# A change to a kernel

A Trainium2 kernel in raw Bass. Each change is traced through the code before it is run; then its result is given, and at the end why.

## The inputs

From the reference program:

~~~python
kernel_name = 'mk_xattn_seq_d1_seqx_r4_2f63df'
_drawn_inputs = setup_inputs
def setup_inputs(seed: int=0):
    np.random.seed(seed)
    _w = jnp.asarray
    def _rec_inputs():
        import jax
        import jax.numpy as jnp
        _rk = jax.random.key(seed)
        x = -0.0003929 + 0.9999 * jax.random.normal(jax.random.fold_in(_rk, 1), (8, 512, 256), jnp.float32)
        _lenS = 512 - jax.random.randint(jax.random.fold_in(_rk, 7), (8,), 0, max(1, 512 // 4) + 1, jnp.int32)
        _lenS2 = 512 - jax.random.randint(jax.random.fold_in(_rk, 8), (8,), 0, max(1, 512 // 4) + 1, jnp.int32)
        _ctx_1024P = jax.random.normal(jax.random.fold_in(_rk, 11), (8, 16, 256), jnp.float32)
        _ctx_1024c = jax.random.dirichlet(jax.random.fold_in(_rk, 511), 0.3 * jnp.ones((16,), jnp.float32), (8, 512))
        _ctx_1024t = jnp.einsum('bsk,bkd->bsd', _ctx_1024c, _ctx_1024P)
        _ctx_1024t = _ctx_1024t * jax.lax.rsqrt(jnp.mean(jnp.square(_ctx_1024t)) + 1e-12) * 0.953939
        ctx_1024 = 0.000227908 + 0.99994 * (_ctx_1024t + 0.3 * jax.random.normal(jax.random.fold_in(_rk, 611), (8, 512, 256), jnp.float32))
        itok_BxS_0_255 = jax.random.randint(jax.random.fold_in(_rk, 12), (8, 512), 0, 64, jnp.int32)
        return (x, ctx_1024, itok_BxS_0_255)
    x, ctx_1024, itok_BxS_0_255 = _rec_inputs()
    def _L0_xattn_setup():
        import jax, jax.numpy as jnp
        import numpy as np
        import math
        EPS_RMS = 1.1920929e-07
        EPS_DEN = 1e-06
        def rmsnorm(x, gamma):
            ms = jnp.mean(x * x, axis=-1, keepdims=True)
            return x * jax.lax.rsqrt(ms + EPS_RMS) * gamma
        key = jax.random.key(seed)
        ks = jax.random.split(key, 8)
        B, T, K, D = (4, 1024, 64, 256)
        x_tokens = jax.random.normal(ks[0], (B, T, D), dtype=jnp.float32)
        ctx = jax.random.normal(ks[1], (B, K, D), dtype=jnp.float32)
        idx = jnp.sort(jax.random.randint(ks[2], (B, T), 0, K), axis=-1)
        s = 1.0 / math.sqrt(D)
        Wq = jax.random.normal(ks[3], (D, D), dtype=jnp.float32) * s
        Wk = jax.random.normal(ks[4], (D, D), dtype=jnp.float32) * s
        Wv = jax.random.normal(ks[5], (D, D), dtype=jnp.float32) * s
        Wo = jax.random.normal(ks[6], (D, D), dtype=jnp.float32) * s
        return {'x_tokens': x_tokens, 'ctx': ctx, 'ctx_index_per_token': idx, 'gamma_q': jnp.ones((D,), jnp.float32), 'gamma_kv': jnp.ones((D,), jnp.float32), 'Wq': Wq, 'Wk': Wk, 'Wv': Wv, 'Wo': Wo}
    _L0_xattn_all = _L0_xattn_setup()
    _L0_xattn_in = {k: v for k, v in _L0_xattn_all.items() if k in ('gamma_q', 'gamma_kv', 'Wq', 'Wk', 'Wv', 'Wo')}
    del _L0_xattn_all
    return {'x': x, 'ctx_1024': ctx_1024, 'itok_BxS_0_255': itok_BxS_0_255, 'L0_xattn_gamma_q': _L0_xattn_in['gamma_q'], 'L0_xattn_gamma_kv': _L0_xattn_in['gamma_kv'], 'L0_xattn_Wq': _L0_xattn_in['Wq'], 'L0_xattn_Wk': _L0_xattn_in['Wk'], 'L0_xattn_Wv': _L0_xattn_in['Wv'], 'L0_xattn_Wo': _L0_xattn_in['Wo']}
def setup_inputs(seed=0):
    import zlib
    import numpy as np
    out = dict(_drawn_inputs(seed))
    spreads = {'L0_xattn_gamma_q': (1.0, 0.2), 'L0_xattn_gamma_kv': (1.0, 0.2)}
    factors = {}
    for name, (base, spread) in spreads.items():
        noise = np.random.default_rng([zlib.crc32(name.encode()), seed]).standard_normal(out[name].shape)
        drawn = base * np.exp(spread * noise) if base else spread * noise
        out[name] = jnp.asarray(drawn.astype(out[name].dtype))
    for name, factor in factors.items():
        out[name] = (out[name] * factor).astype(out[name].dtype)
    return out
~~~

## The kernel

This version passes the check below. Parts that the changes do not touch are left out, as marked.

~~~python
from contextlib import ExitStack
import concourse.bass as bass
from concourse import mybir
F32 = mybir.dt.float32
F32R = mybir.dt.float32r
I32 = mybir.dt.int32
ALU = mybir.AluOpType
ACT = mybir.ActivationFunctionType
AX = mybir.AxisListType
B, S, D, H = 8, 512, 256, 16
HD = D // H
P = 128
KC = D // P
TPB = S // P
NT = B * TPB
NP = NT // 2
WIN = 3
BLK = 64
ROWS = BLK + WIN - 1
NBLK = S // BLK + 2
# ... lines 21 to 24 left out
AHEAD = 2
# ... lines 26 to 28 left out
BLOCKS = list(range(-1, NBLK - 1))
# ... lines 30 to 39 left out
    for sem, n in waits:
        eng.wait_ge(sem, n)
def over_batches(eng, body, alone=1):
    for b in range(alone):
        body(b)
    with eng.Fori(alone, B - AHEAD) as b:
        body(b)
    for b in range(B - AHEAD, B):
        body(b)
GROUPS = ((0,), (1,), (2, 3), (4, 5), (6, 7))
EDGE = len(GROUPS)
def made_in(g):
    return {0: 1, 2: 2, 4: 3, 8: 4}.get(g)
def window_attention(nc, x_rows, x_cols, ctx_rows, ctx_cols, idx_cols, idx_all, gammas, wq, wkv, wo, out):
    with ExitStack() as stack:
        def sb(name, shape, dt=F32):
            return stack.enter_context(nc.sbuf_tensor(name, shape, dt))
        def pb(name, shape):
            return stack.enter_context(nc.psum_tensor(name, shape, F32))
        def sem(name):
            return stack.enter_context(nc.semaphore(name))
# ... lines 61 to 67 left out
        ones = sb("ones", [P, P])
# ... lines 69 to 83 left out
        col_i32 = sb("col_i32", [P, BLK], I32)
# ... lines 85 to 93 left out
        onehot = sb("onehot", [P, NBLK, P], F32R)
        onehot_near = onehot[:, 0:2 * TPB, :].rearrange("p (u i) t -> p u (i t)", u=2)
        cT = sb("cT", [P, NBLK, KC * ROWS])
        cT_two = sb("cT_two", [P, 2, KC, P], F32R)
        cT_hl = cT_two[:, :, :, :].rearrange("p x k r -> p (x k r)")[:, 0:2 * KC * ROWS].rearrange(
            "p (x k r) -> p x k r", x=2, k=KC)
        edge_hl = sb("edge_hl", [P, 2, KC, B], F32R)
        c_rows = sb("c_rows", [P, NBLK, D])
        c_sq = sb("c_sq", [ROWS, D])
        c_ss = sb("c_ss", [ROWS, NBLK])
        c_var_all = sb("c_var_all", [P, NBLK])
        c_var = c_var_all[0:ROWS, :]
        c_root_all = sb("c_root_all", [P, NBLK])
        c_root = c_root_all[0:ROWS, :]
        c_r0_all = sb("c_r0_all", [P, NBLK])
        c_r0 = c_r0_all[0:ROWS, :]
        c_r0sq = sb("c_r0sq", [ROWS, NBLK])
        c_vr_all = sb("c_vr_all", [P, NBLK])
        c_vr = c_vr_all[0:ROWS, :]
# ... lines 113 to 120 stand in the diff
        x_sq = sb("x_sq", [P, D])
        x_ss = sb("x_ss", [P, 2, 2])
        q_sb = sb("q_sb", [P, 2, 2 * D])
        prod = sb("prod", [P, 2, WIN * D])
        score = sb("score", [P, 2, 2 * WIN * H])
# ... lines 126 to 150 left out
        sq_mem = c_rows[:, :, :].rearrange("p u d -> p (u d)")
        SQ_ONE, SQ_TWO, SQ_EDGE = AHEAD * KC * ROWS, (B - AHEAD) // 2 * KC * P, KC * P
        cT_sq = sq_mem[:, 0:SQ_ONE].rearrange("p (u k r) -> p u k r", u=AHEAD, k=KC)
        two_sq = sq_mem[:, SQ_ONE:SQ_ONE + SQ_TWO].rearrange("p (n k r) -> p n k r", k=KC, r=P)
        edge_sq = sq_mem[:, SQ_ONE + SQ_TWO:SQ_ONE + SQ_TWO + SQ_EDGE].rearrange("p (k r) -> p k r", k=KC)
        k_ps = pb("k_ps", [P, 2, 512])
        v_ps = pb("v_ps", [P, 2, 512])
        q_ps = pb("q_ps", [P, 512])
        a_ps = pb("a_ps", [P, 512])
        o_ps = pb("o_ps", [P, 512])
        kv_ps = pb("kv_ps", [P, 512])
        k_win = k_ps[:, :, :].rearrange("p a b -> p (a b)")
# ... lines 163 to 169 stand in the diff
            return a_ps if g == 0 else q_ps
        def rect_ps(g):
            return scratch_bank(g)[:, 0:2 * WIN * H]
        def den_ps(g):
            return scratch_bank(g)[:, 128:128 + 2 * H].rearrange("p (t h) -> p t h", t=2)
        def inv_ps(g):
            return scratch_bank(g)[:, 192:192 + 2 * H].rearrange("p (t h) -> p t h", t=2)
        def spare_rows(n):
            at = SQ_ONE + SQ_TWO + SQ_EDGE + n * 2 * D
            return sq_mem[0:B, at:at + 2 * D].bitcast(F32R)
        edge_hi, edge_lo = spare_rows(0), spare_rows(1)
        def two_contexts(n):
            b = GROUPS[n][0]
            return cT[:, b:b + 2, :].rearrange("p h (k r) -> p h k r", k=KC)[:, :, :, 1:1 + BLK]
        def two_columns(a):
            return a.rearrange("p k (h r) -> p h k r", h=2)
        edge_columns = cT[:, 0:B, :].rearrange("p u (k r) -> p k u r", k=KC)[:, :, :, ROWS - 1]
        norm_ps = [bank[0:rows, at:at + 2 * B].rearrange("r (n u) -> r n u", n=2)
                   for bank, rows, at in ((q_ps, ROWS, 256), (o_ps, P, 256))]
# ... lines 189 to 212 left out
        rms_step = sem("rms_step")
        ctx_rms = sem("ctx_rms")
# ... lines 215 to 217 left out
        hi_ready = sem("hi_ready")
# ... lines 219 to 230 left out
        cT_squared = sem("cT_squared")
        squares_summed = sem("squares_summed")
        table_here = [sem(f"table_here{b}") for b in range(1, B)]
        rows_zeroed = sem("rows_zeroed")
        edge_high = sem("edge_high")
        edge_split = sem("edge_split")
        edge_done = sem("edge_done")
# ... lines 238 to 246 stand in the diff
        first_k_high = sem("first_k_high")
        first_k_low = sem("first_k_low")
        first_v_ready = sem("first_v_ready")
        first_v_high = sem("first_v_high")
        cols_high = sem("cols_high")
# ... lines 252 to 307 left out
        def weigh_tile(engine, i):
            return engine.tensor_tensor(
                wv_tile[:, i % 2, :].rearrange("p (a d) -> p a d", d=HD), v_tile[:, i, :].rearrange("p (a d) -> p a d", d=HD),
                w_tile[:, i, :].unsqueeze(2).to_broadcast([P, WIN * H, HD]), ALU.mult)
        def a_bank(t):
            return (a_ps, q_ps)[t % 2]
# ... lines 314 to 331 left out
        def _(sp):
# ... lines 333 to 339 left out
            sp.dma_start(cT[:, 0:AHEAD, :],
                         ctx_cols[0:AHEAD, 1].rearrange("b p k r -> p b (k r)")).then_inc(ctx_first, 16)
# ... lines 342 to 347 left out
            sp.dma_start(cT[:, AHEAD:B, :],
                         ctx_cols[AHEAD:B, 1].rearrange("b p k r -> p b (k r)")).then_inc(ctx_loaded, 16)
            sp.dma_start(wo_raw[:, :, :], wo).then_inc(wo_here, 16)
            def place_table(u, slot):
                dst = table[:, slot, :, :]
                for j in range(WIN):
                    sp.dma_start(dst[0:BLK, j, :].bitcast(F32), kv_hi[j:j + BLK, :].bitcast(F32)).then_inc(table_loaded, 16)
                sp.wait_ge(lo_ready, u + 1)
                for j in range(WIN):
                    sp.dma_start(dst[BLK:P, j, :].bitcast(F32), kv_lo[j:j + BLK, :].bitcast(F32)).then_inc(table_loaded, 16)
            def near():
# ... lines 359 to 365 left out
                def place_rows(b, n, src, half, here):
                    at = BLK * (b % 2) if n > 1 else 0
                    for j in range(WIN):
                        if n == 1:
                            to, frm = slice(half, half + BLK), slice(j, j + BLK)
                        else:
                            first, end = (1, BLK) if j == 0 else (0, BLK) if j == 1 else (0, BLK - 1)
                            to, frm = slice(half + first, half + end), slice(at + first + j - 1, at + end + j - 1)
                        sp.dma_start(table[to, b, j, :].bitcast(F32), src[frm, :].bitcast(F32)).then_inc(here, 16)
                def place_batch(b, n):
                    here = table_here[b - 1]
                    sp.wait_ge(hi_ready, n + 1)
                    place_rows(b, n, kv_hi, 0, here)
                    sp.wait_ge(lo_ready, n + 1)
                    place_rows(b, n, kv_lo, BLK, here)
                def zero_rows():
                    sp.wait_ge(spread_zero, 1)
                    for half in (0, BLK):
                        sp.dma_start(table[half:half + 1, 2:B, 0, :].bitcast(F32),
                                     spread_mv[B:2 * B - 2, :].bitcast(F32)).then_inc(rows_zeroed, 16)
                def place_edges():
                    for ready, src, half in ((edge_hi_ready, edge_hi, 0), (edge_lo_ready, edge_lo, BLK)):
                        sp.wait_ge(ready, 1)
                        sp.dma_start(table[half + BLK - 1:half + BLK, 2:B, WIN - 1, :].bitcast(F32),
# ... lines 390 to 415 left out
            def other():
# ... lines 417 to 420 left out
                def load_context(b):
                    if not is_first(b):
                        sp.wait_ge(cT_split, b * NBLK)
# ... lines 424 to 426 left out
                    if not is_first(b):
                        sp.wait_ge(ctx_squared, b * NBLK)
                    sp.dma_start(c_rows[0:ROWS, :, :], ctx_rows[b].rearrange("c r d -> r c d")).then_inc(ctx_loaded, 16)
# ... lines 430 to 436 left out
                def body(b):
                    load_index(b)
                    load_context(b)
                    for c in range(NBLK):
                        u = b * NBLK + c
                        if c == 0 and not is_first(b):
                            wait_all(sp, (v_ready, TPB * b), (hi_ready, u + 1))
                        else:
                            sp.wait_ge(hi_ready, u + 1)
# ... lines 446 to 462 left out
        def _(pool):
            nc.gpsimd.memset(ones[:, :], 1.0).then_inc(ones_ready, 1)
            nc.gpsimd.iota(row_i32[:, :], pattern=[[0, 1]], base=0, channel_multiplier=1).then_inc(row_step, 1)
            nc.gpsimd.iota(col_i32[:, :], pattern=[[1, BLK]], base=0, channel_multiplier=0).then_inc(col_ready, 1)
            nc.gpsimd.iota(batch_i32[:, :], pattern=[[-1, B]], base=P, channel_multiplier=1).then_inc(col_ready, 1)
# ... lines 468 to 479 stand in the diff
                pool.wait_ge(wo_high, 1)
                nc.gpsimd.tensor_tensor(wo_hl[:, 1, :, :], wo_raw[:, :, :], wo_hl[:, 0, :, :].bitcast(F32),
                                        ALU.subtract).then_inc(wo_split, 1)
            def near():
                def square_contexts():
                    pool.wait_ge(ctx_first, 16)
                    pool.wait_ge(ctx_loaded, 16)
                    for n in range(AHEAD, EDGE):
                        last = nc.gpsimd.tensor_tensor(two_columns(two_sq[:, n - AHEAD]), two_contexts(n), two_contexts(n),
                                                       ALU.mult)
                    last.then_inc(cT_squared, 1)
                    edges = edge_columns.unsqueeze(2).to_broadcast([P, KC, P // B, B])
                    nc.gpsimd.tensor_tensor(edge_sq[:, :, :].rearrange("p k (n u) -> p k n u", u=B), edges, edges,
                                            ALU.mult).then_inc(cT_squared, 1)
# ... lines 494 to 499 left out
                def weigh(g):
# ... lines 501 to 504 left out
                    nc.gpsimd.tensor_tensor(
                        wv[:, g % 2, :].rearrange("p (a d) -> p a d", d=HD),
                        v_sb[:, g % 2, :].rearrange("p (a d) -> p a d", d=HD),
                        w_sb[:, g % 2, :].unsqueeze(2).to_broadcast([P, 2 * WIN * H, HD]), ALU.mult).then_inc(pair_wv, 1)
                def weigh_prior(s):
# ... lines 510 to 514 left out
                    return nc.gpsimd.tensor_tensor(
                        wv[:, 0, s * n:(s + 1) * n].rearrange("p (a d) -> p a d", d=HD),
                        v_sb[:, 0, s * n:(s + 1) * n].rearrange("p (a d) -> p a d", d=HD),
                        w_sb[:, 0, s * WIN * H:(s + 1) * WIN * H].unsqueeze(2).to_broadcast([P, WIN * H, HD]), ALU.mult)
                def weigh_last():
# ... lines 520 to 523 left out
                    nc.gpsimd.tensor_tensor(
# ... lines 525 to 527 left out
                        ALU.mult).then_inc(last_wv[0], 1)
                def residual(g):
                    pool.wait_ge(pair_copied, g + 1)
                    rows = x_sb[:, 2 * g:2 * g + 2, :].rearrange("p i d -> p (i d)")
                    nc.gpsimd.tensor_tensor(rows, o_sb[:, g % 2, :], rows, ALU.add).then_inc(pair_res, 1)
# ... lines 533 to 580 left out
        def _(act):
            act.wait_ge(ones_ready, 1)
            nc.scalar.activation(c_root[0:1, 0:1], ones[0:1, 0:1], ACT.Sqrt)
# ... lines 584 to 586 left out
            def ctx_sqrt(g, slots, rows=ROWS):
                act.wait_ge(ctx_var, g + 1)
                nc.scalar.activation(c_root_all[0:rows, slots], c_var_all[0:rows, slots], ACT.Sqrt).then_inc(ctx_root, 1)
            def wkv_hi(k):
                act.wait_ge(wkv_here[k], 16)
                act.wait_ge(gamma_here, 16)
                nc.scalar.activation(wkv_hl[:, 0, k, :], wkv_raw[:, k, :], ACT.Copy,
                                     scale=gkv_sb[:, k:k + 1]).then_inc(wkv_high, 1)
            def wq_hi():
                act.wait_ge(wq_here, 16)
                for k in range(KC):
                    last = nc.scalar.activation(wq_hl[:, 0, k, :], wq_raw[:, k, :], ACT.Copy, scale=gq_sb[:, k:k + 1])
                last.then_inc(wq_high, 1)
            def near():
# ... lines 601 to 613 left out
                def edge_rows_high():
                    act.wait_ge(edge_done, 1)
                    act.wait_ge(ctx_rms, 2)
                    nc.scalar.activation(edge_hi, edge_ps, ACT.Copy, scale=c_rms_all[0:B, EDGE:EDGE + 1]).then_inc(
                        edge_hi_ready, 1)
                def context_root_square(g, slots, rows=ROWS):
                    act.wait_ge(rms_step, 4 * g + 1)
                    nc.scalar.activation(norm_ps[g][:, 0, 0:slots.stop - slots.start], c_r0_all[0:rows, slots],
                                         ACT.Square).then_inc(rms_step, 1)
                def kv_high(u):
                    act.wait_ge(kv_ready, u + 1)
                    act.wait_ge(ctx_rms, 1 if u < AHEAD else 2)
# ... lines 626 to 634 stand in the diff
                                         first_cT[:, :, j:j + BLK].unsqueeze(2).to_broadcast([P, KC, 2, BLK]),
# ... lines 636 to 642 stand in the diff
                    act.wait_ge(*((kv_ready, 1) if j == WIN - 1 else (first_v_ready, j + 1)))
                    nc.scalar.activation(table[:, 0, j, D:2 * D], first_values[j], ACT.Copy,
                                         scale=first_rms[:, j:j + 1]).then_inc(
                        hi_ready if j == WIN - 1 else first_v_high, 1)
                def columns_high(g):
                    act.wait_ge(xT_loaded[g % 2], 16 * (g // 2 + 1))
                    if g >= 2:
                        act.wait_ge(q_done, g - 1)
                    nc.scalar.activation(xT_hl[:, g % 2, 0].rearrange("p s k t -> p (s k t)"),
                                         xT[:, g % 2].rearrange("p s k t -> p (s k t)"), ACT.Copy).then_inc(cols_high, 1)
                def make_onehot(b):
                    bank = k_ps[:, 1, :] if b == 0 else kv_ps[:, :]
# ... lines 655 to 657 left out
                    nc.scalar.activation(onehot_near[:, b % 2, :], bank, ACT.Relu, bias=one_less[:, :]).then_inc(onehot_made, 1)
                def query_copy(g):
# ... lines 660 to 662 left out
                    nc.scalar.activation(q_sb[:, g % 2, :], q_ps[:, :], ACT.Copy).then_inc(pair_q, 1)
# ... lines 664 to 674 left out
                def values_copy(g, s):
# ... lines 676 to 679 left out
                    nc.scalar.activation(v_sb[:, g % 2, s * n:(s + 1) * n], v_win[:, 0:n], ACT.Copy).then_inc(tile_v_copied, 1)
                def square_tokens(g, s):
# ... lines 682 to 687 left out
                    nc.scalar.activation(x_sq[:, :], x_sb[:, t, :], ACT.Square, scale=SQ_SCALE,
# ... lines 689 to 714 left out
                def spread_columns(b):
# ... lines 716 to 718 left out
                    nc.scalar.activation(spread_st[:, b % 2, :], spread_row[:, :], ACT.Copy,
                                         scale=batch_is[:, b:b + 1]).then_inc(spread_st_ready, 1)
                act.wait_ge(ctx_first, 16)
                nc.scalar.activation(cT_sq[:, 0:AHEAD, :, :].rearrange("p u k r -> p (u k r)"),
                                     cT[:, 0:AHEAD, :].rearrange("p u n -> p (u n)"), ACT.Square).then_inc(cT_squared, 1)
# ... lines 724 to 734 stand in the diff
                make_onehot(0)
                query_copy(0)
                columns_high(1)
                first_values_high(0)
                context_high(1)
                first_values_high(1)
                columns_high(2)
# ... lines 742 to 751 left out
                columns_high(3)
# ... lines 753 to 755 left out
                ctx_sqrt(1, slice(AHEAD, EDGE + 1), P)
# ... lines 757 to 760 left out
                context_root_square(1, slice(AHEAD, EDGE + 1), P)
                values_copy(1, 1)
                columns_high(4)
# ... lines 764 to 774 left out
                for g in range(3, NP):
                    copy_out(g - 3)
                    if g + 2 < NP:
                        columns_high(g + 2)
# ... lines 779 to 805 left out
            def other():
                def ctx_square(u, slot, loads):
# ... lines 808 to 810 left out
                    nc.scalar.activation(c_sq[:, :], c_rows[0:ROWS, slot, :], ACT.Square,
# ... lines 812 to 817 left out
                def kv_high(g, u, slot):
                    act.wait_ge(kv_ready, u + 1)
                    act.wait_ge(ctx_rms, g + 1)
                    if not is_first(u):
                        act.wait_ge(table_loaded, u * 32 * WIN)
                    nc.scalar.activation(kv_hi[0:ROWS, :], kv_ps[0:ROWS, :], ACT.Copy,
                                         scale=c_rms[:, slot:slot + 1]).then_inc(hi_ready, 1)
                def columns_high(t, i, loads):
                    act.wait_ge(xT_loaded[i // 2], loads)
                    nc.scalar.activation(xT_hl[:, i // 2, 0, i % 2], xT[:, i // 2, i % 2], ACT.Copy).then_inc(xT_high, 1)
                def attention_high(t, i, bank=a_ps):
                    act.wait_ge(aT_ready, t + 1)
                    nc.scalar.activation(aT_hl[:, 0, 0, i % 2].rearrange("p k t -> p (k t)"), bank[:, 0:D],
# ... lines 831 to 836 left out
                columns_high(0, 0, 16)
                columns_high(1, 1, 16)
                wq_hi()
                def square_tokens(b, i):
# ... lines 841 to 847 left out
                    nc.scalar.activation(x_sq[:, :], x_sb[:, t, :], ACT.Square, scale=SQ_SCALE,
                                         accum_out=x_ss[:, i // 2, i % 2:i % 2 + 1]).then_inc(x_squared, 1)
                def body(b):
# ... lines 851 to 856 left out
                    for i in range(TPB):
# ... lines 858 to 863 left out
                        nc.scalar.activation(q_tile[:, i % 2, :], q_ps[:, 0:D], ACT.Copy).then_inc(q_copied, 1)
                        if i < 2:
                            if not is_first(b):
                                act.wait_ge(q_ready, t - 1)
                            columns_high(t + 2, i + 2, 16 * (b + 1))
                        elif not is_last(b):
                            act.wait_ge(q_ready, t - 1)
                            columns_high(t + 2, i - 2, 16 * (b + 2))
# ... lines 872 to 874 left out
                        nc.scalar.activation(v_tile[:, i, :], v_win[:, 0:WIN * D], ACT.Copy).then_inc(v_copied, 1)
# ... lines 876 to 884 left out
        def _(dve):
# ... lines 886 to 890 left out
            nc.vector.tensor_scalar(above[:, :], idx_max[:, :], float(BLK - 1), None, ALU.is_gt).then_inc(outside_step, 1)
# ... lines 892 to 895 left out
            nc.vector.tensor_scalar(row_and[:, :], row_i32[:, :], BLK - 1, None, ALU.bitwise_and)
# ... lines 897 to 899 left out
            nc.vector.tensor_scalar(minus_row[:, :], row_and[:, :], -1.0, None, ALU.mult)
            nc.vector.tensor_copy(group_of[:, :], group_i32[:, :]).then_inc(row_step, 1)
            dve.wait_ge(outside_summed, 1)
            nc.vector.tensor_copy(path_flag[0:1, 0:1], q_ps[0:1, 0:1]).then_inc(flag_ready, 1)
            dve.wait_ge(row_step, 3)
            nc.vector.tensor_scalar(slope[:, :], group_of[:, :], 2.0, None, ALU.mult).then_inc(spread_step, 1)
            nc.vector.tensor_scalar(offset[:, :], group_of[:, :], 1.0, -1.0, ALU.mult, ALU.add).then_inc(spread_step, 1)
            dve.wait_ge(col_ready, 2)
            nc.vector.tensor_scalar(batch_i32[:, :], batch_i32[:, :], 31, None, ALU.bitwise_and).then_inc(spread_step, 1)
            nc.vector.scalar_tensor_tensor(one_less[:, :], row_of[:, :], minus_row[:, :], ones[:, 0:1], ALU.mult,
                                           ALU.add).then_inc(spread_step, 1)
            dve.wait_ge(spread_step, 4)
            nc.vector.tensor_scalar(batch_is[:, :], batch_i32[:, :], 0.0, None, ALU.is_equal).then_inc(spread_step, 1)
            for u in range(2):
                last = nc.vector.tensor_scalar(spread_row[:, u * BLK:(u + 1) * BLK], col_i32[:, :], slope[:, :],
                                               offset[:, :], ALU.mult, ALU.add)
            last.then_inc(spread_step, 1)
            def ctx_variance(g, slots, sums, rows=ROWS):
                if not is_first(g):
                    dve.wait_ge(ctx_rms, g)
                nc.vector.tensor_scalar(c_var_all[0:rows, slots], sums, 1.0 / D, EPS_RMS, ALU.mult, ALU.add).then_inc(ctx_var, 1)
            def wkv_low(k):
                dve.wait_ge(wkv_high, k + 1)
                nc.vector.scalar_tensor_tensor(wkv_hl[:, 1, k, :], wkv_raw[:, k, :], gkv_sb[:, k:k + 1],
                                               wkv_hl[:, 0, k, :].bitcast(F32), ALU.mult, ALU.subtract).then_inc(wkv_split, 1)
            def wq_low(k):
                dve.wait_ge(wq_high, 1)
                nc.vector.scalar_tensor_tensor(wq_hl[:, 1, k, :], wq_raw[:, k, :], gq_sb[:, k:k + 1],
                                               wq_hl[:, 0, k, :].bitcast(F32), ALU.mult, ALU.subtract).then_inc(wq_split, 1)
# ... lines 929 to 933 left out
            def kv_low(u, slot):
                dve.wait_ge(hi_ready, u + 1)
                nc.vector.scalar_tensor_tensor(kv_lo[0:ROWS, :], kv_ps[0:ROWS, :], c_rms[:, :].unsqueeze(2)[:, slot, :],
                                               kv_hi[0:ROWS, :].bitcast(F32), ALU.mult, ALU.subtract).then_inc(lo_ready, 1)
            def near():
                def first_columns_low(j):
                    dve.wait_ge(first_cT_high, j + 1)
                    nc.vector.tensor_tensor(
                        first_hl[:, 1, j, :, :].rearrange("p k (h r) -> p k h r", h=2),
                        first_cT[:, :, j:j + BLK].unsqueeze(2).to_broadcast([P, KC, 2, BLK]),
                        first_hl[:, 0, j, :, :].rearrange("p k (h r) -> p k h r", h=2).bitcast(F32),
                        ALU.subtract).then_inc(first_cT_split, 1)
                def first_keys_low(j):
                    dve.wait_ge(first_k_high, j + 1)
                    nc.vector.scalar_tensor_tensor(
                        table[BLK:P, 0, j, 0:D], first_keys[j][BLK:P, :], first_rms[BLK:P, j:j + 1],
                        table[BLK:P, 0, j, 0:D].bitcast(F32), ALU.mult, ALU.subtract).then_inc(first_k_low, 1)
                def first_values_low(j):
                    dve.wait_ge(*((hi_ready, 1) if j == WIN - 1 else (first_v_high, j + 1)))
                    return nc.vector.scalar_tensor_tensor(
                        table[BLK:P, 0, j, D:2 * D], first_values[j][BLK:P, :], first_rms[BLK:P, j:j + 1],
                        table[BLK:P, 0, j, D:2 * D].bitcast(F32), ALU.mult, ALU.subtract)
# ... lines 956 to 959 left out
                def rows_low(n):
                    dve.wait_ge(hi_ready, n + 1)
                    nc.vector.scalar_tensor_tensor(kv_lo[:, :], kv_ps[:, :], c_rms_all[:, n:n + 1], kv_hi[:, :].bitcast(F32),
                                                   ALU.mult, ALU.subtract).then_inc(lo_ready, 1)
# ... lines 964 to 967 left out
                def edge_rows_low():
                    dve.wait_ge(edge_hi_ready, 1)
                    nc.vector.scalar_tensor_tensor(edge_lo, edge_ps, c_rms_all[0:B, EDGE:EDGE + 1], edge_hi.bitcast(F32),
                                                   ALU.mult, ALU.subtract).then_inc(edge_lo_ready, 1)
                def ctx_norms(g, slots, rows):
                    square_of, fix = (norm_ps[g][:, n, 0:slots.stop - slots.start] for n in range(2))
                    def guess():
                        dve.wait_ge(ctx_root, g + 1)
                        nc.vector.reciprocal(c_r0_all[0:rows, slots], c_root_all[0:rows, slots]).then_inc(rms_step, 1)
                    def near_one():
                        dve.wait_ge(rms_step, 4 * g + 2)
                        nc.vector.tensor_tensor(c_vr_all[0:rows, slots], square_of, c_var_all[0:rows, slots], ALU.mult).then_inc(rms_step, 1)
                    def correction():
                        dve.wait_ge(rms_step, 4 * g + 3)
# ... lines 982 to 988 stand in the diff
                    nc.vector.tensor_reduce(den_ps(g), w_raw[:, :].rearrange("p (t j h) -> p t h j", t=2, j=WIN),
                                            AX.X, ALU.add).then_inc(summed, 1)
                def bound(g):
                    dve.wait_ge(summed, g + 1)
                    dve.wait_ge(x_squared, 2 * g + 2)
# ... lines 994 to 998 left out
                def normalize(g):
# ... lines 1000 to 1002 left out
                    nc.vector.tensor_tensor(
                        w_sb[:, g % 2, :].rearrange("p (t j h) -> p t j h", t=2, j=WIN),
                        w_raw[:, :].rearrange("p (t j h) -> p t j h", t=2, j=WIN),
                        inv_ps(g).unsqueeze(2).to_broadcast([P, 2, WIN, H]), ALU.mult).then_inc(pair_w, 1)
                def product(g, s):
# ... lines 1008 to 1011 left out
                    nc.vector.tensor_tensor(
                        prod[:, s, :].rearrange("p (j d) -> p j d", j=WIN),
                        k_win[:, 0:WIN * D].rearrange("p (j d) -> p j d", j=WIN),
                        q_sb[:, g % 2, s * D:(s + 1) * D].unsqueeze(1).to_broadcast([P, WIN, D]),
                        ALU.mult).then_inc(tile_prod, 1)
# ... lines 1017 to 1031 left out
                def weigh_last():
# ... lines 1033 to 1036 left out
                    nc.vector.tensor_tensor(
                        wv[:, 1, n:2 * n].rearrange("p (a d) -> p a d", d=HD),
                        v_win[:, 0:n].rearrange("p (a d) -> p a d", d=HD),
                        w_sb[:, 1, WIN * H:2 * WIN * H].unsqueeze(2).to_broadcast([P, WIN * H, HD]),
                        ALU.mult).then_inc(last_wv[1], 1)
                def residual_prior():
                    rows = x_sb[:, NT - 4:NT - 2, :].rearrange("p i d -> p (i d)")
                    dve.wait_ge(pair_o, NP - 1)
                    nc.vector.tensor_tensor(rows, kv_ps[:, :], rows, ALU.add).then_inc(prior_res, 1)
# ... lines 1046 to 1050 left out
                def spread_rows():
                    dve.wait_ge(spread_here, 32)
                    dve.wait_ge(spread_zero, 1)
                    nc.vector.scalar_tensor_tensor(spread_mv[0:B, :], spread_i32[0:B, :], 1.0, spread_i32[0:B, :],
                                                   ALU.mult, ALU.mult).then_inc(spread_ready, 1)
# ... lines 1056 to 1065 stand in the diff
                for step in norms[1:]:
# ... lines 1067 to 1074 stand in the diff
                    rows_low(u)
                    if u + 1 < len(GROUPS):
                        two_low(u + 1)
                def weights(g):
                    sums(g)
# ... lines 1080 to 1082 left out
                norms = ctx_norms(1, slice(AHEAD, EDGE + 1), P)
                product(0, 0)
                first_values_low(0)
                context_low(1, 1)
                product(0, 1)
# ... lines 1088 to 1094 stand in the diff
                weights(0)
                product(1, 1)
                dve.wait_ge(squares_summed, 2)
                ctx_variance(1, slice(AHEAD, EDGE + 1), o_ps[:, AHEAD:EDGE + 1], P)
                reduce(1)
                norms[0]()
                product(2, 0)
                for step in norms[1:]:
# ... lines 1103 to 1134 left out
            def other():
                def ctx_norms(g, slots):
                    def guess():
                        dve.wait_ge(ctx_root, g + 1)
                        nc.vector.reciprocal(c_r0[:, slots], c_root[:, slots]).then_inc(rms_step, 1)
                    def its_square():
                        dve.wait_ge(rms_step, 4 * g + 1)
                        nc.vector.tensor_tensor(c_r0sq[:, slots], c_r0[:, slots], c_r0[:, slots], ALU.mult).then_inc(rms_step, 1)
                    def near_one():
                        dve.wait_ge(rms_step, 4 * g + 2)
                        nc.vector.tensor_tensor(c_vr[:, slots], c_r0sq[:, slots], c_var[:, slots], ALU.mult).then_inc(rms_step, 1)
                    def correction():
                        dve.wait_ge(rms_step, 4 * g + 3)
                        nc.vector.tensor_scalar(c_fix[:, slots], c_vr[:, slots], -0.5, 1.5, ALU.mult, ALU.add).then_inc(rms_step, 1)
                    def corrected():
                        dve.wait_ge(rms_step, 4 * g + 4)
                        nc.vector.tensor_tensor(c_rms[:, slots], c_r0[:, slots], c_fix[:, slots], ALU.mult).then_inc(ctx_rms, 1)
                    return guess, its_square, near_one, correction, corrected
                def make_onehots(t, t_in):
                    if not is_first(t):
                        dve.wait_ge(v_ready, t)
                    for c, blk in enumerate(BLOCKS):
                        last = nc.vector.tensor_scalar(onehot[:, c, :], idx_tiles[:, t_in, :], float(BLK * blk), row_of[:, :],
                                                       ALU.subtract, ALU.is_equal)
                    last.then_inc(onehot_ready, 1)
                def attention_low(t, i, bank=a_ps):
                    dve.wait_ge(aT_high, t + 1)
                    nc.vector.tensor_tensor(aT_hl[:, 0, 1, i % 2].rearrange("p k t -> p (k t)"), bank[:, 0:D],
# ... lines 1163 to 1167 left out
                def weights(b, i):
                    pair = 2 * b + i // 2 - 1
                    t = TPB * b + i
                    at = (i - 2) % TPB
                    both = slice(at, at + 2)
                    raw = w_raw[:, :].rearrange("p (t n) -> p t n", t=2)
                    def square():
                        dve.wait_ge(score_ready, t)
                        nc.vector.scalar_tensor_tensor(raw, score_tile[:, both, :], 0.0, score_tile[:, both, :],
                                                       ALU.max, ALU.mult).then_inc(squared_ready, 1)
# ... lines 1178 to 1181 left out
                    def bound():
                        dve.wait_ge(den_step, 3 * pair + 1)
                        dve.wait_ge(x_squared, t)
                        nc.vector.scalar_tensor_tensor(den_max[:, :, :], x_ss[:, at // 2, :].unsqueeze(2).to_broadcast([P, 2, H]),
# ... lines 1186 to 1189 left out
                    def normalize():
                        dve.wait_ge(den_step, 3 * pair + 3)
                        nc.vector.tensor_tensor(
                            w_tile[:, both, :].rearrange("p t (j h) -> p t j h", j=WIN),
                            raw.rearrange("p t (j h) -> p t j h", j=WIN),
                            den_inv[:, :, :].unsqueeze(2).to_broadcast([P, 2, WIN, H]), ALU.mult).then_inc(w_ready, 1)
# ... lines 1196 to 1201 left out
                def body(b):
                    dve.wait_ge(ctx_squared, NBLK * (b + 1))
                    ctx_variance(b, slice(0, NBLK), c_ss[:, :])
                    for step in ctx_norms(b, slice(0, NBLK)):
                        step()
                    for c in range(NBLK):
                        u = b * NBLK + c
                        context_low(u + 1, c)
                        kv_low(u, c)
                    dve.wait_ge(idx_loaded, 16 * (b + 1))
                    for i in range(TPB):
# ... lines 1213 to 1225 left out
                        nc.vector.tensor_tensor(
                            prod[:, i % 2, :].rearrange("p (j d) -> p j d", j=WIN),
                            k_win[:, 0:WIN * D].rearrange("p (j d) -> p j d", j=WIN),
                            q_tile[:, i % 2, :].unsqueeze(1).to_broadcast([P, WIN, D]), ALU.mult).then_inc(prod_ready, 1)
# ... lines 1230 to 1249 left out
        def _(pe):
            pe.wait_ge(ones_ready, 1)
            def keep_warm(n, bank):
                for _ in range(n):
                    nc.tensor.matmul(bank[:, 0:P], ones[:, :], ones[:, :], start=True, stop=True)
            keep_warm(WARM, v_win)
            pe.wait_ge(outside_step, 3)
            nc.tensor.matmul(q_ps[0:1, 0:1], outside[:, :], ones[:, 0:1], start=True, stop=True).then_inc(outside_summed, 1)
            keep_warm(3, v_win)
            def project(to, columns, weights_hl, which=range(len(PARTS))):
                for n in which:
                    x, y = PARTS[n]
                    for k in range(KC):
                        last = nc.tensor.matmul(to, columns[:, x, k, :], weights_hl[:, y, k, :],
# ... lines 1264 to 1274 stand in the diff
                    pe.wait_ge(cT_squared, 3)
                    for n in range(AHEAD, EDGE + 1):
                        for k in range(KC):
                            cols = edge_sq[:, k, :] if n == EDGE else two_sq[:, n - AHEAD, k, :]
                            last = nc.tensor.matmul(o_ps[:, n:n + 1], cols, ones[:, 0:1], start=(k == 0), stop=(k == KC - 1))
                    last.then_inc(squares_summed, 1)
# ... lines 1281 to 1284 left out
                def first_products(to, j, at, which):
                    for n in which:
                        x, y = PARTS[n]
                        for k in range(KC):
                            last = nc.tensor.matmul(to, first_hl[:, x, j, k, :], wkv_hl[:, y, k, at:at + D],
# ... lines 1290 to 1292 left out
                def spread(b):
# ... lines 1294 to 1298 left out
                    bank = k_ps[:, 1, :] if b == 0 else kv_ps[:, :]
                    nc.tensor.matmul(bank, spread_st[:, b % 2, :], spread_mv[:, :], start=True, stop=True).then_inc(spread_done, 1)
                def kv_project(u):
                    pe.wait_ge(cT_split, u)
                    if u == 1:
                        last = project(kv_ps[0:ROWS, :], cT_hl, wkv_hl)
# ... lines 1305 to 1311 left out
                def query(g):
# ... lines 1313 to 1317 left out
                    for s in range(2):
                        last = project(q_ps[:, s * D:(s + 1) * D], xT_hl[:, g % 2, :, s], wq_hl)
                    last.then_inc(q_done, 1)
                def gather(b, i, to, at, done):
                    for j in range(WIN):
                        last = nc.tensor.matmul(to[:, j * D:(j + 1) * D], onehot_near[:, b % 2, i * P:(i + 1) * P],
                                                table[:, b, j, at:at + D], start=True, stop=True)
                    last.then_inc(done, 1)
                def keys(g, s):
# ... lines 1327 to 1339 left out
                    gather(b, i, k_win, 0, tile_k)
                def values(g, s):
# ... lines 1342 to 1344 left out
                    gather(t // TPB, t % TPB, v_win, D, tile_v)
                def transpose_tile(to, slot, s):
                    at = s * WIN * D
                    for k in range(KC):
                        for j in range(WIN):
                            last = nc.tensor.matmul(to[:, k * P:(k + 1) * P],
                                                    wv[:, slot, at + j * D + k * P:at + j * D + (k + 1) * P],
# ... lines 1352 to 1363 left out
                        pe.wait_ge(pair_copied, g)
                    for s in range(2):
                        last = project(o_ps[:, s * D:(s + 1) * D], aT_hl[:, g % 2, :, s], wo_hl)
                    last.then_inc(pair_o, 1)
                def project_whole(to, g, s):
# ... lines 1369 to 1376 stand in the diff
                    first_products(first_keys[j], j, 0, [0, 1])
# ... lines 1378 to 1391 stand in the diff
                first_products(first_values[1], 1, D, [0, 1, 2]).then_inc(first_v_ready, 1)
                keys(0, 1)
                first_products(first_values[2], 2, D, [0, 1, 2]).then_inc(kv_ready, 1)
                kv_project(1)
                query(1)
# ... lines 1397 to 1454 left out
            def other():
                def gather(i, to, at, done):
                    for j in range(WIN):
                        for c in range(NBLK):
                            last = nc.tensor.matmul(to[:, j * D:(j + 1) * D], onehot[:, c, :], table[:, c, j, at:at + D],
                                                    start=(c == 0), stop=(c == NBLK - 1))
# ... lines 1461 to 1481 left out
                def body(b):
                    for c in range(NBLK):
                        u = b * NBLK + c
# ... lines 1485 to 1487 left out
                        project(kv_ps[0:ROWS, :], cT_hl, wkv_hl).then_inc(kv_ready, 1)
                    for i in range(TPB):
# ... lines 1490 to 1495 left out
                        project(q_ps[:, 0:D], xT_hl[:, i // 2, :, i % 2], wq_hl).then_inc(q_ready, 1)
                        if i == 0:
                            pe.wait_ge(table_loaded, 32 * WIN * (NBLK * (b + 1)))
# ... lines 1499 to 1501 left out
                        gather(i, k_win, 0, k_ready)
                        if not first_tile(b, i):
                            pe.wait_ge(v_copied, t)
                        gather(i, v_win, D, v_ready)
# ... lines 1506 to 1547 left out
~~~

## The check

Each version is built for the chip and then run in the instruction-level simulator with its race detector on. The run must end, and the outputs must be finite and agree with the reference within bounds. A version can fail by a data race, a semaphore race, a deadlock, NaN or inf, wrong values, a read of memory that it has not written, or a refusal by the build. The simulator fills memory that was never written with NaN and refuses most reads of bytes that still belong to an earlier tile.

## Change 1, to the kernel above

~~~diff
--- before.py
+++ after.py
@@ -113,8 +113,8 @@
         c_fix = sb("c_fix", [ROWS, NBLK])
         c_rms_all = sb("c_rms_all", [P, NBLK])
         c_rms = c_rms_all[0:ROWS, :]
-        shift = sb("shift", [P, WIN, P])
-        first_rms = sb("first_rms", [P, WIN])
+        first_norms = slice(NBLK - WIN - 1, NBLK)
+        first_rms = c_rms_all[:, NBLK - WIN - 1:NBLK - 1]
         kv_hi = sb("kv_hi", [P, 2 * D], F32R)
         kv_lo = sb("kv_lo", [P, 2 * D], F32R)
         table = sb("table", [P, NBLK, WIN, 2 * D], F32R)
@@ -163,7 +163,6 @@
         v_win = v_ps[:, :, :].rearrange("p a b -> p (a b)")
         first_keys = (a_ps[:, 0:D], o_ps[:, 0:D], kv_ps[:, 0:D])
         first_values = (v_ps[:, 0, 0:D], v_ps[:, 1, 0:D], a_ps[:, D:2 * D])
-        shifted_ps = q_ps[:, 384:384 + WIN]
         prior_banks = (a_ps, k_ps[:, 0, :])
         last_banks = (a_ps, v_ps[:, 0, :])
         def scratch_bank(g):
@@ -238,9 +237,6 @@
         edge_hi_ready = sem("edge_hi_ready")
         edge_lo_ready = sem("edge_lo_ready")
         edge_here = sem("edge_here")
-        shift_ready = sem("shift_ready")
-        shifted = sem("shifted")
-        first_rms_ready = sem("first_rms_ready")
         first_cT_high = sem("first_cT_high")
         first_cT_split = sem("first_cT_split")
         first_k_ready = sem("first_k_ready")
@@ -468,12 +464,6 @@
             pool.wait_ge(ones_ready, 1)
             nc.gpsimd.affine_select(out=ident[:, :], in_=ones[:, :], compare_op=ALU.is_equal, fill=0.0, base=0,
                                     pattern=[[-1, P]], channel_multiplier=1).then_inc(ident_ready, 1)
-            for j in range(WIN):
-                last = nc.gpsimd.affine_select(out=shift[:, j, :].rearrange("p (h r) -> p h r", h=2),
-                                               in_=ones[:, :].rearrange("p (h r) -> p h r", h=2),
-                                               compare_op=ALU.is_equal, fill=0.0, base=-j,
-                                               pattern=[[0, 2], [-1, BLK]], channel_multiplier=1)
-            last.then_inc(shift_ready, 1)
             def split_wo():
                 pool.wait_ge(wo_here, 16)
                 nc.gpsimd.tensor_copy(wo_hl[:, 0, :, :], wo_raw[:, :, :]).then_inc(wo_high, 1)
@@ -626,9 +616,9 @@
                     if u >= 2:
                         for b in GROUPS[u - 1]:
                             act.wait_ge(table_here[b - 1], 32 * WIN)
-                    rows = ROWS if u == 1 else P
+                    rows, at = (ROWS, NBLK - 1) if u == 1 else (P, u)
                     nc.scalar.activation(kv_hi[0:rows, :], kv_ps[0:rows, :], ACT.Copy,
-                                         scale=c_rms_all[0:rows, u:u + 1]).then_inc(hi_ready, 1)
+                                         scale=c_rms_all[0:rows, at:at + 1]).then_inc(hi_ready, 1)
                 def first_columns_high(j):
                     act.wait_ge(ctx_first, 16)
                     nc.scalar.activation(first_hl[:, 0, j, :, :].rearrange("p k (h r) -> p k h r", h=2),
@@ -636,7 +626,7 @@
                                          ACT.Copy).then_inc(first_cT_high, 1)
                 def first_keys_high(j):
                     act.wait_ge(first_k_ready, j + 1)
-                    act.wait_ge(first_rms_ready, 1)
+                    act.wait_ge(ctx_rms, 1)
                     nc.scalar.activation(table[:, 0, j, 0:D], first_keys[j], ACT.Copy,
                                          scale=first_rms[:, j:j + 1]).then_inc(first_k_high, 1)
                 def first_values_high(j):
@@ -724,11 +714,11 @@
                 for j in range(WIN):
                     first_columns_high(j)
                 wkv_hi(0)
-                ctx_sqrt(0, slice(0, AHEAD))
+                ctx_sqrt(0, first_norms)
                 wkv_hi(1)
-                context_root_square(0, slice(0, AHEAD))
+                context_root_square(0, first_norms)
+                columns_high(0)
                 wq_hi()
-                columns_high(0)
                 spread_columns(0)
                 for j in range(WIN):
                     first_keys_high(j)
@@ -982,7 +972,11 @@
                         nc.vector.tensor_scalar(fix, c_vr_all[0:rows, slots], -0.5, 1.5, ALU.mult, ALU.add).then_inc(rms_step, 1)
                     def corrected():
                         dve.wait_ge(rms_step, 4 * g + 4)
-                        nc.vector.tensor_tensor(c_rms_all[0:rows, slots], c_r0_all[0:rows, slots], fix, ALU.mult).then_inc(ctx_rms, 1)
+                        last = nc.vector.tensor_tensor(c_rms_all[0:rows, slots], c_r0_all[0:rows, slots], fix, ALU.mult)
+                        if g == 0:
+                            firsts = slice(slots.start, slots.start + WIN)
+                            last = nc.vector.tensor_tensor(c_rms_all[BLK:P, firsts], c_r0_all[0:BLK, firsts], fix[0:BLK, 0:WIN], ALU.mult)
+                        last.then_inc(ctx_rms, 1)
                     return guess, near_one, correction, corrected
                 def sums(g):
                     dve.wait_ge(squared, g + 1)
@@ -1056,10 +1050,10 @@
                     nc.vector.tensor_copy(spread_mv[32:32 + B, :], spread_i32[32:32 + B, :]).then_inc(spread_ready, 1)
                 spread_rows()
                 dve.wait_ge(squares_summed, 1)
-                ctx_variance(0, slice(0, AHEAD), k_win[0:ROWS, 0:AHEAD])
+                ctx_variance(0, first_norms, k_win[0:ROWS, 0:(WIN + 1) * BLK:BLK])
                 for j in range(WIN):
                     first_columns_low(j)
-                norms = ctx_norms(0, slice(0, AHEAD), ROWS)
+                norms = ctx_norms(0, first_norms, ROWS)
                 wkv_low(0)
                 norms[0]()
                 wkv_low(1)
@@ -1067,8 +1061,6 @@
                     step()
                 wq_low(0)
                 wq_low(1)
-                dve.wait_ge(shifted, 1)
-                nc.vector.tensor_copy(first_rms[:, :], shifted_ps).then_inc(first_rms_ready, 1)
                 for j in range(WIN):
                     first_keys_low(j)
                 def context_step(u):
@@ -1088,7 +1080,7 @@
                 first_values_low(1)
                 first_values_low(2).then_inc(lo_ready, 1)
                 reduce(0)
-                kv_low(1, 1)
+                kv_low(1, NBLK - 1)
                 two_low(2)
                 edge_columns_low()
                 product(1, 0)
@@ -1264,11 +1256,12 @@
                                                 start=(n == 0 and k == 0), stop=(n == len(PARTS) - 1 and k == KC - 1))
                 return last
             def near():
-                def sum_squares(first, end, group, bank, n):
-                    pe.wait_ge(cT_squared, group + 1)
-                    for u in range(first, end):
+                def sum_first_squares():
+                    pe.wait_ge(cT_squared, 1)
+                    for n in range(WIN + 1):
                         for k in range(KC):
-                            last = nc.tensor.matmul(bank[0:ROWS, u * n:(u + 1) * n], cT_sq[:, u, k, :], ones[:, 0:n],
+                            at = k * ROWS + n if n < WIN else (KC + k) * ROWS
+                            last = nc.tensor.matmul(k_win[0:ROWS, n * BLK:(n + 1) * BLK], sq_mem[:, at:at + ROWS], ones[:, 0:BLK],
                                                     start=(k == 0), stop=(k == KC - 1))
                     last.then_inc(squares_summed, 1)
                 def sum_group_squares():
@@ -1369,8 +1362,8 @@
                     for k in range(KC):
                         last = nc.tensor.matmul(to, aT_last[:, g % 2, s, k, :], wo_last[:, k, :], start=(k == 0), stop=(k == KC - 1))
                     return last
-                sum_squares(0, AHEAD, 0, k_win, 1)
-                keep_warm(3, v_win)
+                sum_first_squares()
+                keep_warm(1, v_win)
                 pe.wait_ge(wkv_high, KC)
                 for j in range(WIN):
                     pe.wait_ge(first_cT_split, j + 1)
@@ -1378,14 +1371,9 @@
                 pe.wait_ge(wkv_split, KC)
                 for j in range(WIN):
                     first_products(first_keys[j], j, 0, [2]).then_inc(first_k_ready, 1)
-                pe.wait_ge(ctx_rms, 1)
-                pe.wait_ge(shift_ready, 1)
-                for j in range(WIN):
-                    last = nc.tensor.matmul(shifted_ps[:, j:j + 1], shift[0:ROWS, j, :], c_rms[:, 0:1], start=True, stop=True)
-                last.then_inc(shifted, 1)
                 spread(0)
                 pe.wait_ge(wq_split, KC)
-                pe.wait_ge(first_rms_ready, 1)
+                pe.wait_ge(ctx_rms, 1)
                 query(0)
                 keys(0, 0)
                 first_products(first_values[0], 0, D, [0, 1, 2]).then_inc(first_v_ready, 1)
~~~

### Trace

1. The hunks, in order.
 - `shift` and the `first_rms` buffer go. `first_norms` = slice(6, 10), and `first_rms` becomes `c_rms_all[:, 6:9]`.
 - `shifted_ps` (in `q_ps`) goes.
 - Semaphores `shift_ready`, `shifted` and `first_rms_ready` go.
 - Pool: the `affine_select` loop for `shift` goes.
 - ACT: `kv_high(1)` scales by column 9. `first_keys_high` waits on `ctx_rms`. The root and root-square use slots 6..9. `columns_high(0)` moves before `wq_hi()`.
 - DVE: `corrected` gains a second write for g == 0. `ctx_variance(0, ...)` reads `k_win` at step 64. The `shifted` copy goes. `kv_low(1, NBLK - 1)`.
 - PE: `sum_first_squares` writes four 64-column strips of `k_win`. `keep_warm` falls from 3 to 1. The shift matmuls go. `spread(0)` now stands before the `ctx_rms` wait.

2. Sizes. NBLK = 512/64 + 2 = 10, ROWS = 66, KC = 2, AHEAD = 2, EDGE = 5. The second norm group uses `slice(AHEAD, EDGE + 1)`, columns 2..5, and the first now uses 6..9. They are disjoint within the 10 columns. SBUF use shrinks.

3. Does the shifted read of `sq_mem` give the right rows? ACT writes `cT_sq` as (u k r), offsets 0..263. For n = 0, k = 0 the weights are 0:66; k = 1, 66:132. For n = 2, k = 0: 2:68; k = 1: 68:134. Output row r holds the sum for context row r + n, correct while r + n is at most 65, so for r in 0..63 at n = 2. Rows 64 and 65 mix in columns of the next k or of u = 1; these are written squares, finite and nonnegative. For n = 3: 132:198 and 198:264, exactly batch 1. The maximum, 264, stops before `two_sq`, which Pool writes. PE waits `cT_squared` >= 1 as the old `group + 1` did with group 0. Could a Pool increment satisfy that wait? Pool's two come after `ctx_first` and `ctx_loaded`, and the same wait with the same writers guarded the same columns before; the passing version ran it under the detector with that range.

4. PSUM accumulation. The strips are `k_win[0:66, 0:64]` through `[192:256]`, all in `k_ps` bank 0. Each strip is finished (k = 0 start, k = 1 stop) before the next one starts, so clearing the bits over the bank, as the Trainium skill's PSUM page describes for `first_mm`, hurts no open group. Both operands are fp32, and N = 64 matches `ones[:, 0:BLK]`. DVE reads `0:256:64`, four columns 0, 64, 128, 192, each the start of a strip. The target `c_var_all[0:66, 6:10]` has four columns too.

5. The norm chain. `norm_ps[0]` is `q_ps[0:66, 256:272]` as (n = 2, u = 8); width 4 fits in 8. `rms_step` runs: guess to 1, ACT square after >= 1 to 2, `near_one` after 2 to 3, correction after 3 to 4, `corrected` after 4. The second group starts at 4g + 1 = 5 after its own guess. No count changed, since the added instruction does not increment `rms_step`.

6. The added `tensor_tensor` writes `c_rms_all[64:128, 6:9]` from `c_r0_all[0:64, 6:9]` and `fix[0:64, 0:3]`. Inputs are one SBUF and one PSUM, both starting at partition 0; only one comes from PSUM. The output starts at quadrant 2, with 64 partitions. Shapes are [64, 3] all round. Its inputs are guess and correction results, both completed before the `rms_step` >= 4 wait. It does not read what the instruction in front writes.

7. Do the two writes collide? The first writes partitions 0..65 in columns 6..9, and the second writes 64..127 in columns 6..8, so partitions 64 and 65 are written twice with no wait between. By the skill's VectorE page, an instruction whose output starts in a different quadrant from the previous output is held until every earlier Vector instruction has finished. Here W is quadrant 0 and the new output is quadrant 2, so it is held, and the right duplicate value lands last. How the detector views same-engine writes is not stated. The printed DVE code does let one increment on `last` cover an earlier instruction (the two `spread_row` halves before `last.then_inc(spread_step, 1)`), which is the same assumption of in-order completion. This narrows the doubt without removing it entirely.

8. Values. `first_hl` carries the 64 rows twice (h = 2), so partition 64 + r needs the scale of row r + j. The second write gives exactly that from column 6 + j, and partitions 0..63 have it from the first. Batch 1 in `kv_high(1)` and `kv_low(1, 9)` reads partitions 0..65 of column 9, which the second write leaves alone. Other `kv_high` and `rows_low` calls keep columns 2..4, and the edges keep column 5. Unwritten partitions 66..127 of column 9 are not read by these lines.

9. Readers of `first_rms`. ACT `first_keys_high` waits `ctx_rms` >= 1, which only the second DVE write raises. `first_values_high` comes later on the same queue. DVE `first_keys_low` waits `first_k_high`, which follows ACT's wait and hence the DVE increment, so the read-after-write closes. `first_values_low` waits on ACT results that come later still.

10. Does `query(0)` overwrite `q_ps` too early? It covers columns 256..271. PE now waits `ctx_rms` >= 1 immediately before it; that increment comes from the last reader of `fix`. The ACT square and its DVE read precede it in the chain. The old `first_rms_ready` protected `shifted_ps` as well, which no longer exists. `keys(0, 0)` overwrites `k_win`; the DVE variance read also completed before that increment.

11. `spread(0)` now precedes the `ctx_rms` wait. It writes `k_ps[:, 1, :]`, bank 1, and DVE's variance read is of bank 0; different banks do not collide. Its own operand waits lie in lines left out. `spread_st` has `spread_st_ready`, raised before any use of `ctx_rms` on ACT, so no cycle arises.

12. Deadlock. ACT: `wkv_hi(0)`, `ctx_sqrt(0)`, `wkv_hi(1)`, root square, `columns_high(0)`, `wq_hi()`. DVE: variance, columns low, `wkv_low(0)`, guess, `wkv_low(1)`, then the rest. `wkv_low(1)` needs `wkv_hi(1)`, which precedes the wait for the guess. `columns_high(0)` waits only on an x DMA. PE needs `first_cT_split`, `wkv_split`, `wq_split`, then `ctx_rms`; inside `near()` DVE raises all four without a PE result beyond `squares_summed`. No cycle.

13. Removed waits. `shift_ready` also implied `ident` was ready; `ident_ready` is still raised, and its waits are in lines left out. DVE's wait on `shifted` implied PE's key products were done, but `first_keys_low` gets that through `first_k_ready` and `first_k_high`.

14. The forecast is a pass. The riskiest access is the double write of partitions 64 and 65, closed by the VectorE queue order and the hold on a changed output quadrant; its readers are closed by `last.then_inc(ctx_rms, 1)`. The remaining possibility is a data race report there or a hidden wait that leaned on `shift_ready`.

Verdict before the run: it passes the check (chance of passing: 82 in 100).

### Result

The version failed with a data race.

~~~text
RaceCondition: Single-core race (core 0)
WRITE(c_rms_all) without proper synchronization with prior op WRITE(c_rms_all) which is DVE instruction #30, but this WRITE is only synchronized with DVE instructions through #29.
Prior Instruction I-2551 : DVE TensorTensor wait:S[rms_step]>=4 out=[dt.float32@c_rms_all_set+6:[[10, 66], [1, 4]]] in=[dt.float32@c_r0_all_set+6:[[10, 66], [1, 4]], dt.float32@q_ps_set+264:[[512, 66], [1, 4]]] op=AluOpType.mult 
Current Instruction I-2552 : DVE TensorTensor out=[dt.float32@c_rms_all_set+646:[[10, 64], [1, 3]]] in=[dt.float32@c_r0_all_set+6:[[10, 64], [1, 3]], dt.float32@q_ps_set+264:[[512, 64], [1, 3]]] op=AluOpType.mult  update:S[ctx_rms]++1
~~~

## Trying a fix

Step 7 names it: I-2551 (DVE #30, offset 6, 66 partitions) and I-2552 (offset 646 = 64*10 + 6, 64 partitions) share partitions 64 and 65. I-2552 is synchronized only through #29. Disjoint writes remove the overlap without another semaphore.

~~~diff
--- before.py
+++ after.py
@@ -973,7 +973,10 @@
                     def corrected():
                         dve.wait_ge(rms_step, 4 * g + 4)
-                        last = nc.vector.tensor_tensor(c_rms_all[0:rows, slots], c_r0_all[0:rows, slots], fix, ALU.mult)
+                        end = BLK if g == 0 else rows
+                        last = nc.vector.tensor_tensor(c_rms_all[0:end, slots], c_r0_all[0:end, slots], fix[0:end, :], ALU.mult)
                         if g == 0:
                             firsts = slice(slots.start, slots.start + WIN)
+                            tail = slice(firsts.stop, slots.stop)
+                            nc.vector.tensor_tensor(c_rms_all[BLK:rows, tail], c_r0_all[BLK:rows, tail], fix[BLK:rows, WIN:WIN + 1], ALU.mult)
                             last = nc.vector.tensor_tensor(c_rms_all[BLK:P, firsts], c_r0_all[0:BLK, firsts], fix[0:BLK, 0:WIN], ALU.mult)
                         last.then_inc(ctx_rms, 1)
~~~

Group 0 now writes partitions 0..63 of columns 6..9, partitions 64..65 of column 9, and partitions 64..127 of columns 6..8. No element is written twice, and every one that is read is covered. The last write alone raises ctx_rms, covering earlier writes as in the passing spread_row code. Group 1 and the counts stay unchanged. The risk is a later fault hidden by this stop, likely around the moved spread(0) or removed waits. Chance of passing: 85 in 100.

The patched version passed the check.

The run confirms that three disjoint writes, with `ctx_rms` raised by the third, pass the check; the patched version was not run on a chip. This cures the fault: no element of `c_rms_all` is written twice in group 0, so no order between the writes is needed. The change is kept whole, at the price of one more DVE instruction. The later fault that the forecast feared did not appear.

## Why change 1 failed

The deciding rule behind the message: two DVE writes that overlap need a wait or an explicit drain between them that orders the second after the first has completed, even in adjacent instructions. The rule does not reach TensorE matmuls of one row tile: the `keep_warm` matmuls write `bank[:, 0:P]` again and again with no wait, and the version with them passes. Before the change nothing overlapped here: `corrected` wrote `c_rms_all` once per group, in separate columns, and `first_rms` was a buffer of its own, filled by one copy after `shifted`. On a chip the VectorE page's model would likely hold the added write, but no vendor document describes that model.

The trace in hindsight. Step 7 found the exact overlap and then closed it. It used the hold model, which describes the chip, as though the race detector applied it, while admitting that the detector's view "is not stated".

Its supporting analogy fails. The two `spread_row` halves write `u * BLK:(u + 1) * BLK`, columns 0..63 and 64..127, which are disjoint. They show that one increment may cover an earlier instruction for a later reader, not that two overlapping writes may go unordered. The patched version uses the precedent within that limit.

The printed neighbours showed the same discipline for a read after a write: in `ctx_norms`, each step after `guess` waits on `rms_step`, though every step except the ACT square sits on DVE. Step 14 repeated the error by saying that the queue order and the hold close the double write; neither is a semaphore wait or an explicit drain. The values in step 8 and the reader ordering in step 9 agree with the code.

To carry over. When an instruction is added beside another on the same engine, TensorE apart, intersect their output rectangles in partitions and columns. If they overlap, look for a semaphore wait or an explicit drain that orders the second after the first has completed, or make the rectangles disjoint, because an increment on the last one orders later readers but not the two writes.
